# A change to a kernel

A Trainium2 kernel in Tile for eight cores. Each change is traced through the code before it is run; then its result is given, and at the end why.

## The inputs

From the reference program:

~~~python
kernel_name = 'mk_xattn_ffn_d1_seqx_r4_c09d8c'
~~~

The reference program's inputs, by name, type and shape, before any split over the cores:

~~~text
x: bfloat16 [8, 100, 256]
ctx_1024: bfloat16 [8, 361, 256]
L0_ffn_ln1_g: bfloat16 [256]
L0_ffn_ln1_b: bfloat16 [256]
L0_ffn_attn_w: bfloat16 [256, 256]
L0_ffn_ln2_g: bfloat16 [256]
L0_ffn_ln2_b: bfloat16 [256]
L0_ffn_gate_w: bfloat16 [8, 256]
L0_ffn_gate_proj: bfloat16 [8, 1024, 256]
L0_ffn_up_proj: bfloat16 [8, 1024, 256]
L0_ffn_down_proj: bfloat16 [8, 256, 1024]
~~~

## The kernel

This version passes the check below.

~~~python
from concourse import bass, mybir
F32, BF16, U32 = mybir.dt.float32, mybir.dt.bfloat16, mybir.dt.uint32
A = mybir.AluOpType
ACT = mybir.ActivationFunctionType
AP = bass.AP
def input_shard_spec():
    c = ("core_a", "core_b", "hbm")
    return {"x": (c, None, None), "ctx_1024": (c, None, None)}
NT, NS, H, E8, FI = 100, 361, 256, 8, 1024
P, L = 12, 32
W = NT + 2 * (P - 1)
BIG = 1.0e30
def view(t, p0, n, off, dims):
    b = t[p0 : p0 + n]
    return AP(b.tensor, b.offset + off, [list(b.ap[0])] + [list(d) for d in dims])
def kernel(tc, ins, outs):
    nc = tc.nc
    x_in, ctx_in, out = ins["x"], ins["ctx_1024"], outs[0]
    g1_in, b1_in = ins["L0_ffn_ln1_g"], ins["L0_ffn_ln1_b"]
    g2_in, b2_in = ins["L0_ffn_ln2_g"], ins["L0_ffn_ln2_b"]
    aw_in, gw_in = ins["L0_ffn_attn_w"], ins["L0_ffn_gate_w"]
    wg_in, wu_in, wd_in = ins["L0_ffn_gate_proj"], ins["L0_ffn_up_proj"], ins["L0_ffn_down_proj"]
    V, S, G, PE = nc.vector, nc.scalar, nc.gpsimd, nc.tensor
    from contextlib import ExitStack
    with tc.manual_schedule(), ExitStack() as st, ExitStack() as s1:
        sb = st.enter_context(tc.tile_pool(name="sb", bufs=1))
        psM = st.enter_context(tc.psum_pool(name="psM", bufs=3))
        psD = st.enter_context(tc.psum_pool(name="psD", bufs=1))
        sw = s1.enter_context(tc.tile_pool(name="sw", bufs=1))
        wn = s1.enter_context(tc.tile_pool(name="wn", bufs=3))
        rot = s1.enter_context(tc.tile_pool(name="rot", bufs=3))
        psT = s1.enter_context(tc.psum_pool(name="psT", bufs=2))
        psU = s1.enter_context(tc.psum_pool(name="psU", bufs=1))
        xb = sb.tile([NT, H], BF16, name="xb")
        nc.sync.dma_start(out=xb[:], in_=x_in[0])
        cb = sb.tile([128, 3, H], BF16, name="cb")
        nc.scalar.dma_start(out=cb[:, 0:2, :], in_=ctx_in[0, 0:256, :].rearrange("(m r) d -> r m d", r=128))
        G.memset(cb[96:128, 2, :], 0.0)
        nc.sync.dma_start(out=cb[0 : NS - 256, 2, :], in_=ctx_in[0, 256:NS, :])
        jb = sb.tile([128, 512], BF16, name="jb")
        V.memset(jb[:], 0.0)
        pd = psD.tile([128, 512], F32, name="pd")
        def spin(n, w=512):
            for _ in range(n):
                PE.matmul(pd[:, 0:w], lhsT=jb[:, 0:128], rhs=jb[:, 0:w], start=True, stop=True)
        idb = sb.tile([128, 128], BF16, name="idb")
        fib = sb.tile([128, 128], BF16, name="fib")
        idf = sb.tile([128, 128], F32, name="idf")
        for t_, base, step in ((idb, 0, -1), (fib, -127, 1), (idf, 0, -1)):
            V.memset(t_[:], 0.0)
            G.affine_select(out=t_[:], in_=t_[:], compare_op=A.not_equal, fill=1.0, base=base, pattern=[[step, 128]], channel_multiplier=1)
        eps = sb.tile([128, 2], F32, name="eps")
        V.memset(eps[:, 0:1], 1e-5)
        V.memset(eps[:, 1:2], 1e-10)
        warm = sb.tile([128, 1], F32, name="warm")
        S.activation(out=warm[:], in_=eps[:, 0:1], func=ACT.Sqrt)
        ones = sb.tile([128, 128], F32, name="ones")
        V.memset(ones[:], 1.0)
        rw = sw.tile([33, NS], F32, name="rw")
        bb = sw.tile([33, NT], F32, name="bb")
        V.memset(rw[:], 0.0)
        V.memset(rw[32:33, :], 256.0)
        V.memset(bb[:], 0.0)
        V.memset(bb[0:1, :], 1.0)
        Sd = sw.tile([128, 6, W], F32, name="Sd")
        G.memset(Sd[:], BIG)
        R = sw.tile([64, L + 1, W + 1], F32, name="R")
        V.memset(R[:, :, 0:1], BIG)
        for q in (0, 32):
            V.memset(R[q : q + 1, 0, 0:1], 0.0)
        mm = [sb.tile([64, L + 1], F32, name="mm%d" % i) for i in range(2)]
        for t_ in mm:
            V.memset(t_[:, 0:1], 0.0)
        Dd = sw.tile([64, L + 1, W], F32, name="Dd")
        G.memset(Dd[:], BIG)
        gT = sb.tile([128, E8, 2, FI], BF16, name="gT")
        uT = sb.tile([128, E8, 2, FI], BF16, name="uT")
        dT = sb.tile([128, E8, 8, H], BF16, name="dT")
        wts = {}
        def load_weights(i):
            e, n = divmod(i, 3)
            if n < 2:
                wt = wn.tile([128, 8, H], BF16, name="wt")
                nc.sync.dma_start(out=wt[:], in_=(wg_in, wu_in)[n][e].rearrange("(t p) h -> p t h", p=128))
            else:
                wt = wn.tile([128, 2, FI], BF16, name="wd")
                nc.sync.dma_start(out=wt[:], in_=wd_in[e].rearrange("(m p) i -> p m i", p=128))
            wts[i] = wt
        for i in range(2):
            load_weights(i)
        def moments(name, src):
            st6 = sb.tile([NT, 6], F32, name=name + "6")
            mv = sb.tile([NT, 2], F32, name=name + "mv")
            V.bn_stats(out=st6[:], in_=src)
            V.bn_aggr(out=mv[:], in_=st6[:])
            return mv
        def normed(name, src, mv, rs):
            o = sb.tile([NT, H], F32, name=name)
            V.tensor_scalar(out=o[:], in0=src, scalar1=mv[:, 0:1], scalar2=rs, op0=A.subtract, op1=A.mult)
            return o
        NP = 384
        aa = sb.tile([128, 3], F32, name="aa")
        junk = sw.tile([128, 2, H], F32, name="junk")
        cT = sw.tile([128, 2, 2, NP], F32, name="cT")
        xT = sb.tile([128, 2, NT], F32, name="xT")
        mv0 = moments("l0", xb[:])
        r0 = sb.tile([NT, 2], F32, name="r0")
        S.activation(out=r0[:, 0:1], in_=mv0[:, 1:2], func=ACT.Sqrt, bias=eps[0:NT, 0:1])
        S.activation(out=junk[:, 1, :], in_=cb[:, 1, :], func=ACT.Square, accum_out=aa[:, 1:2])
        V.reciprocal(out=r0[:, 0:1], in_=r0[:, 0:1])
        xl = normed("xl", xb[:], mv0, r0[:, 0:1])
        V.tensor_scalar(out=r0[:, 1:2], in0=mv0[:, 1:2], scalar1=r0[:, 0:1], scalar2=r0[:, 0:1], op0=A.mult, op1=A.mult)
        V.scalar_tensor_tensor(out=junk[0 : NS - 256, 0, :], in0=cb[0 : NS - 256, 2, :], scalar=1.0, in1=cb[0 : NS - 256, 2, :], op0=A.mult, op1=A.mult, accum_out=aa[0 : NS - 256, 2:3])
        spin(5)
        pn = psT.tile([128, 8, 128], BF16, name="ps")
        pa = psM.tile([128, 512], F32, name="pm")
        pb = psM.tile([128, 512], F32, name="pm")
        def forward(m):
            for k in range(2):
                PE.transpose(pn[:, 2 * m + k, :], cb[:, m, k * 128 : (k + 1) * 128], idb[:])
        def backward(m, c0, c1, dst, d0):
            n = min(128, NS - 128 * m)
            for k in range(2):
                PE.matmul(dst(k, d0, d0 + c1 - c0), lhsT=cb[0:n, m, k * 128 : (k + 1) * 128], rhs=fib[0:n, 128 - n + c0 : 128 - n + c1], start=True, stop=True)
        def on_a(k, a, b):
            return pa[:, 128 * k + a : 128 * k + b]
        def on_b(k, a, b):
            return pb[:, 256 * k + a : 256 * k + b]
        forward(0)
        backward(2, 0, 105, on_a, 0)
        backward(1, 0, 23, on_a, 105)
        S.copy(out=cT[:, 0, :, 0:128], in_=pn[:, 0:2, :])
        S.copy(out=cT[:, 1, :, 0:128], in_=pa[:, 0:256].rearrange("p (k c) -> p k c", k=2))
        backward(1, 23, 128, on_b, 0)
        backward(0, 0, 128, on_b, 105)
        ps = psM.tile([128, 512], F32, name="pm")
        for k in range(2):
            PE.transpose(ps[:, k * NT : (k + 1) * NT], xl[:, k * 128 : (k + 1) * 128], idf[0:NT, 0:NT])
        PE.transpose(ps[0:1, 2 * NT : 3 * NT], r0[:, 1:2], idf[0:NT, 0:NT])
        V.tensor_scalar(out=xT[:].rearrange("p k c -> p (k c)"), in0=ps[:, 0 : 2 * NT], scalar1=-2.0, scalar2=None, op0=A.mult)
        V.tensor_copy(out=bb[32:33, :], in_=ps[0:1, 2 * NT : 3 * NT])
        S.activation(out=junk[:, 1, :], in_=cb[:, 0, :], func=ACT.Square, accum_out=aa[:, 0:1])
        ps = pd
        for m in (2, 1, 0):
            n = min(128, NS - 128 * m)
            PE.transpose(ps[0:1, 128 * m : 128 * m + n], aa[0:n, m : m + 1], idf[0:n, 0:n])
        S.copy(out=rw[0:1, :], in_=view(ps, 0, 1, NS - 1, [[-1, NS]]))
        S.copy(out=cT[:, 1, :, 128:NS], in_=pb[:].rearrange("p (k c) -> p k c", k=2)[:, :, 0 : NS - 128])
        for m in range(3):
            n = min(128, NS - 128 * m)
            nq = -(-n // 32)
            sc = aa[0:n, m : m + 1]
            pf = psM.tile([128, 512], F32, name="pm")
            pr = psM.tile([128, 512], F32, name="pm")
            for dr, ps in ((0, pf), (1, pr)):
                for k in range(2):
                    PE.matmul(ps[0:n, 0:NT], lhsT=cT[:, dr, k, 128 * m : 128 * m + n], rhs=xT[:, k, :], start=(k == 0), stop=False)
                q = 32 * (1 - dr)
                PE.matmul(ps[0:n, 0:NT], lhsT=rw[q:33, 128 * m : 128 * m + n], rhs=bb[q:33, :], start=False, stop=True)
            d2 = rot.tile([128, NT], F32, name="d2")
            if m == 2:
                S.activation(out=d2[0:n, :], in_=pf[0:n, 0:NT], func=ACT.Relu, bias=sc)
            else:
                V.tensor_scalar(out=d2[0:n, :], in0=pf[0:n, 0:NT], scalar1=sc, scalar2=0.0, op0=A.add, op1=A.max)
            for q in range(nq):
                p = 4 * m + q
                w = min(32, n - 32 * q)
                S.activation(out=Sd[32 * q : 32 * q + w, m, 2 * p : 2 * p + NT], in_=d2[32 * q : 32 * q + w, :], func=ACT.Sqrt)
            if m == 0:
                forward(1)
                forward(2)
                S.copy(out=cT[:, 0, :, 128:NP], in_=pn[:, 2:6, :].rearrange("p (m k) c -> p k m c", k=2))
            for q in range(nq):
                p = 4 * m + q
                w = min(32, n - 32 * q)
                dst, src = Sd[32 * q : 32 * q + w, 3 + m, 2 * p : 2 * p + NT], view(pr, 32 * q, w, NT - 1, [[-1, NT]])
                if m == 2:
                    S.activation(out=dst, in_=src, func=ACT.Relu)
                else:
                    V.tensor_scalar(out=dst, in0=src, scalar1=0.0, scalar2=None, op0=A.max)
            S.activation(out=Sd[0:n, 3 + m, 8 * m : 8 * m + 106], in_=Sd[0:n, 3 + m, 8 * m : 8 * m + 106], func=ACT.Sqrt)
            for dr in range(2):
                (nc.sync, nc.scalar)[dr].dma_start(out=Dd[32 * dr + 4 * m : 32 * dr + 4 * m + 4, 1 : L + 1, 8 * m : W], in_=Sd[:, 3 * dr + m, 8 * m : W])
        awn = sw.tile([128, 2, H], BF16, name="awn")
        G.dma_start(out=awn[:], in_=aw_in.rearrange("(m r) d -> r m d", r=128))
        gb = sb.tile([128, 4, 2], BF16, name="gb")
        for n, a in enumerate((g1_in, b1_in, g2_in, b2_in)):
            G.dma_start(out=gb[:, n, :], in_=a.rearrange("(k p) -> p k", p=128), allow_slow_non_contiguous=True)
        gwn = sb.tile([8, H], BF16, name="gwn")
        G.dma_start(out=gwn[:], in_=gw_in[:])
        nid = sw.tile([128, 128, 2], F32, name="nid")
        nan_ = sw.tile([128, 128, 2], F32, name="nan_")
        for t_, base, step in ((nid, 0, -1), (nan_, -127, 1)):
            G.memset(t_[:], 0.0)
            G.affine_select(out=t_[:], in_=t_[:], compare_op=A.not_equal, fill=-1.0, base=base, pattern=[[step, 128], [0, 2]], channel_multiplier=1)
        nid, nan_ = (t_[:].rearrange("p c b -> p (c b)") for t_ in (nid, nan_))
        NJ = NT - 1
        Dg = sb.tile([NT, NT + 1], F32, name="Dg")
        DgC = sb.tile([NT, NT + 1], F32, name="DgC")
        for t_ in (Dg, DgC):
            G.memset(t_[:], 0.0)
        G.affine_select(out=Dg[:], in_=Dg[:], compare_op=A.not_equal, fill=-1.0, base=-NJ, pattern=[[1000, NT + 1]], channel_multiplier=1)
        G.affine_select(out=Dg[:], in_=Dg[:], compare_op=A.not_equal, fill=float(2 * NS - 2), base=-NJ - NT, pattern=[[1, NT + 1]], channel_multiplier=1)
        irow = sb.tile([128, 3], F32, name="irow")
        G.iota(irow[:], pattern=[[256, 3]], base=0, channel_multiplier=2, allow_small_or_imprecise_dtypes=True)
        Rt = sb.tile([NJ, 2, NS + 1], F32, name="Rt")
        G.memset(Rt[:, :, 0:1], BIG)
        ic = sb.tile([NT, 1], F32, name="ic")
        G.memset(ic[:], float(2 * NS - 2))
        it8 = sb.tile([NT, 8], F32, name="it8")
        G.iota(it8[:], pattern=[[1, 8]], base=0, channel_multiplier=0, allow_small_or_imprecise_dtypes=True)
        gbf = sb.tile([128, 4, 2], F32, name="gbf")
        G.tensor_copy(out=gbf[:], in_=gb[:])
        awT = sb.tile([128, 2, H], F32, name="awT")
        gwT = sb.tile([128, 2, 8], F32, name="gwT")
        b1b = sb.tile([128, 2, NT], F32, name="b1b")
        brow = sb.tile([NT, H], F32, name="brow")
        wg_ = sb.tile([128, 2, H], F32, name="wg_")
        cmean = sb.tile([128, H], F32, name="cmean")
        def small_a():
            ps = psT.tile([128, 8, 128], BF16, name="ps")
            for k in range(2):
                for m in range(2):
                    PE.transpose(ps[:, 2 * k + m, :], awn[:, m, k * 128 : (k + 1) * 128], idb[:])
                PE.transpose(ps[:, 4 + k, 0:8], gwn[:, k * 128 : (k + 1) * 128], idb[0:8, 0:8])
            S.copy(out=awT[:].rearrange("p k c -> p (k c)"), in_=ps[:, 0:4, :].rearrange("p m c -> p (m c)"))
            S.copy(out=gwT[:], in_=ps[:, 4:6, 0:8])
            for k in range(2):
                G.tensor_scalar(out=b1b[:, k, :], in0=ones[:, 0:NT], scalar1=gbf[:, 1, k : k + 1], scalar2=None, op0=A.mult)
            for k in range(2):
                G.tensor_scalar(out=wg_[:, k, :], in0=awT[:, k, :], scalar1=gbf[:, 0, k : k + 1], scalar2=None, op0=A.mult)
        def small_b():
            ps = psM.tile([128, 512], F32, name="pm")
            for k in range(2):
                PE.matmul(ps[0:NT, 0:H], lhsT=b1b[:, k, :], rhs=awT[:, k, :], start=(k == 0), stop=(k == 1))
            S.copy(out=brow[:], in_=ps[0:NT, 0:H])
            ps = psM.tile([128, 512], F32, name="pm")
            for k in range(2):
                PE.matmul(ps[:, 0:H], lhsT=ones[:], rhs=wg_[:, k, :], start=(k == 0), stop=(k == 1))
            S.mul(out=cmean[:], in_=ps[:, 0:H], mul=1.0 / H)
            for k in range(2):
                G.tensor_tensor(out=wg_[:, k, :], in0=wg_[:, k, :], in1=cmean[:], op=A.subtract)
        def turn(i, hf):
            e, n = divmod(i, 3)
            wt = wts[i]
            ps = psT.tile([128, 8, 128], BF16, name="ps")
            if n < 2:
                for it in range(8):
                    PE.transpose(ps[:, it, :], wt[:, it, hf * 128 : (hf + 1) * 128], idb[:])
                dst = (gT, uT)[n][:, e, hf, :]
            else:
                for it in range(4):
                    for m in range(2):
                        PE.transpose(ps[:, 2 * it + m, :], wt[:, m, (4 * hf + it) * 128 : (4 * hf + it + 1) * 128], idb[:])
                dst = dT[:, e, 4 * hf : 4 * hf + 4, :].rearrange("p i c -> p (i c)")
            S.copy(out=dst, in_=ps[:].rearrange("p m c -> p (m c)"))
        U = [psU.tile([128, 512], F32, name="U%d" % b) for b in range(2)]
        UN = 2 * NS - 1
        CE, CH = 2 * (NS - 256) - 1, 512
        for b in range(2):
            PE.matmul(U[b][0:NJ, :], lhsT=jb[:, 0:NJ], rhs=jb[:], start=True, stop=False)
        Rm = sw.tile([128, 4, 106], F32, name="Rm")
        Ru = sw.tile([128, 4, NT], F32, name="Ru")
        up = [31] + list(range(31))
        def crossings(lhsT, rhs, o, last=False):
            n = rhs.shape[1]
            for i, (lo, hi, dst, to) in enumerate(((CE, CH, U[0], 0), (0, CE, U[1], UN - CH), (CH, UN, U[1], 0))):
                a, e = max(o, lo), min(o + n, hi)
                if a < e:
                    PE.matmul(dst[0:NJ, a - lo + to : e - lo + to], lhsT=lhsT, rhs=rhs[:, a - o : e - o], start=False, stop=last and i < 2)
        EL = [(8, 2, 32), (10, 1, 32), (11, 1, NS - 11 * L)]
        Em = [sw.tile([2 * g * w, NT + 2 * g - 2], F32, name="Em%d" % i) for i, (p, g, w) in enumerate(EL)]
        Eu = [sw.tile([2 * g * w, NT], F32, name="Eu%d" % i) for i, (p, g, w) in enumerate(EL)]
        ce = sb.tile([NJ, 4, 8], F32, name="ce")
        cu = sb.tile([NJ, 2, 8], U32, name="cu")
        Ucen, Uedge = U[0][0:NJ, 0 : CH - CE], U[1][0:NJ, 0 : UN - CH + CE]
        for c in range(W):
            if c >= 2:
                V.stream_shuffle(out=Dd[:, 0, c : c + 1], in_=R[:, L, c - 1 : c], mask=up)
            mt = mm[c % 2]
            V.tensor_tensor(out=mt[:, 1 : L + 1], in0=R[:, 1 : L + 1, c], in1=R[:, 0:L, c], op=A.min)
            scan = V.tensor_tensor_scan(out=R[:, :, c + 1], data0=mt[:], data1=Dd[:, :, c], initial=BIG, op0=A.min, op1=A.add)
            if c == 0:
                small_a()
            if c == 4:
                small_b()
            if c % 2 == 0 and c < 96:
                i, hf = divmod(c // 2, 2)
                if hf == 0 and i + 2 < 24:
                    load_weights(i + 2)
                turn(i, hf)
            for m in range(2):
                if c != 105 + 8 * m:
                    continue
                for dr in (1, 0):
                    nc.sync.dma_start(out=Rm[:, 2 * dr + m, :], in_=R[32 * dr + 4 * m : 32 * dr + 4 * m + 4, 1 : L + 1, 1 + 8 * m : 107 + 8 * m])
                for q in range(4):
                    G.tensor_copy(out=Ru[32 * q : 32 * q + 32, m, :], in_=Rm[32 * q : 32 * q + 32, m, 2 * q : 2 * q + NT])
                    S.copy(out=Ru[32 * q : 32 * q + 32, 2 + m, 0:NJ], in_=view(Rm, 32 * q, 32, (2 + m) * 106 + 2 * q + NJ - 1, [[-1, NJ]]))
            for m in range(2):
                if c == 113 + 8 * m:
                    crossings(Ru[:, m, 0:NJ], nid, 256 * m)
                    crossings(Ru[:, 2 + m, 0:NJ], nan_, 2 * (NS - 128 * m - 128) - 1, m == 1)
            for i, (p, g, w) in enumerate(EL):
                if c == NT - 1 + 2 * (p + g - 1):
                    def lanes(p0, n, step):
                        r = R[p0 : p0 + 1, 1:2, 1 + 2 * p : 2 + 2 * p]
                        return AP(r.tensor, r.offset, [[step * r.ap[0][0], n], [W + 1, w], [1, NT + 2 * g - 2]])
                    if g == 1:
                        nc.sync.dma_start(out=Em[i][:], in_=lanes(p, 2, 32))
                    else:
                        for dr in (1, 0):
                            nc.sync.dma_start(out=Em[i][64 * dr : 64 * dr + 64, :], in_=lanes(32 * dr + p, 2, 1))
            if c >= W - 24:
                tick = PE.matmul(pd[:, 0:440], lhsT=jb[:, 0:128], rhs=jb[:, 0:440], start=True, stop=True)
                tc.add_manual_dep(tick.ins, scan.ins.name, mybir.DependencyInfo(mybir.DependencyClass.Sync, mybir.DependencyReason.DATA), reason="pace")
        V.max(out=ce[:, 0, :], in_=Ucen)
        V.max_index(out=cu[:, 0, :], in_max=ce[:, 0, :], in_values=Ucen)
        spin(1)
        for q in range(2):
            S.copy(out=Eu[0][32 * q : 32 * q + 32, :], in_=Em[0][32 * q : 32 * q + 32, 2 * q : 2 * q + NT])
            G.tensor_copy(out=Eu[0][64 + 32 * q : 96 + 32 * q, 0:NJ], in_=view(Em[0], 64 + 32 * q, 32, 2 * q + NJ - 1, [[-1, NJ]]))
        crossings(Eu[0][:, 0:NJ], nid[:, 0:128], 512)
        crossings(Eu[0][:, 0:NJ], nan_[:, 0:128], 2 * (NS - 320) - 1)
        V.tensor_scalar(out=ce[:, 2, 0:1], in0=cu[:, 0, 0:1], scalar1=float(CE), scalar2=None, op0=A.add)
        V.tensor_scalar(out=DgC[0:NJ, 1:NT], in0=idf[0:NJ, 0:NJ], scalar1=ce[:, 2, 0:1], scalar2=None, op0=A.mult)
        S.copy(out=Eu[1][:, 0:NJ], in_=view(Em[1], 0, 64, NJ - 1, [[-1, NJ]]))
        crossings(Em[1][:, 0:NJ], nid[0:64, 0:64], 640)
        crossings(Eu[1][:, 0:NJ], nan_[0:64, 128:192], 2 * (NS - 352) - 1)
        S.copy(out=Eu[2][:, 0:NJ], in_=view(Em[2], 0, 18, NJ - 1, [[-1, NJ]]))
        crossings(Em[2][:, 0:NJ], nid[0:18, 0:18], 704)
        crossings(Eu[2][:, 0:NJ], nan_[0:18, 221:238], 0, True)
        V.max(out=ce[:, 1, :], in_=Uedge)
        V.max_index(out=cu[:, 1, :], in_max=ce[:, 1, :], in_values=Uedge)
        V.tensor_tensor(out=ce[:, 2, 1:2], in0=ce[:, 1, 0:1], in1=ce[:, 0, 0:1], op=A.is_gt)
        V.tensor_scalar(out=ce[:, 2, 2:3], in0=cu[:, 1, 0:1], scalar1=float(UN - CH), scalar2=float(-UN), op0=A.is_ge, op1=A.mult)
        V.tensor_scalar(out=ce[:, 2, 3:4], in0=cu[:, 1, 0:1], scalar1=ce[:, 2, 0:1], scalar2=float(CH), op0=A.subtract, op1=A.add)
        V.tensor_scalar(out=ce[:, 2, 4:5], in0=ce[:, 2, 2:3], scalar1=ce[:, 2, 3:4], scalar2=ce[:, 2, 1:2], op0=A.add, op1=A.mult)
        V.scalar_tensor_tensor(out=Dg[0:NJ, 1:NT], in0=idf[0:NJ, 0:NJ], scalar=ce[:, 2, 4:5], in1=DgC[0:NJ, 1:NT], op0=A.mult, op1=A.add)
        for n in range(2):
            ps = psT.tile([128, 512], F32, name="ps")
            for r0_, r, w in ((0, Ru[:, 0, :], 128), (128, Ru[:, 1, :], 128), (256, Eu[0][0:64, :], 64), (320, Em[1][0:32, :], 32), (352, Em[2][0 : NS - 352, :], NS - 352)):
                PE.matmul(ps[0:NJ, r0_ : r0_ + w], lhsT=r[:, n : n + NJ], rhs=idf[0:w, 0:w], start=True, stop=True)
            S.copy(out=Rt[:, n, 1 : NS + 1], in_=ps[0:NJ, 0:NS])
        hi2 = sb.tile([NJ, 1], F32, name="hi2")
        hii = sb.tile([NJ, 1], mybir.dt.int32, name="hii")
        val = sb.tile([NJ, 2], F32, name="val")
        flag = sb.tile([1, 2], mybir.dt.int32, name="flag")
        def steps():
            cmp, nx, i2 = pools[2:]
            cd, cu_, cl = Rt[:, 0, 0:NS], Rt[:, 1, 0:NS], Rt[:, 0, 1 : NS + 1]
            G.iota(i2[:], pattern=[[2, NS]], base=0, channel_multiplier=0, allow_small_or_imprecise_dtypes=True)
            G.tensor_tensor(out=ic[0:NJ, :], in0=ce[:, 2, 4:5], in1=ce[:, 2, 0:1], op=A.add)
            V.tensor_tensor(out=cmp[:, 0, :], in0=cu_, in1=cd, op=A.is_lt)
            yield
            V.tensor_tensor(out=cmp[:, 2, :], in0=cd, in1=cl, op=A.is_le)
            yield
            V.tensor_tensor(out=cmp[:, 1, :], in0=cu_, in1=cl, op=A.is_le)
            G.tensor_tensor(out=cmp[:, 1, :], in0=cmp[:, 1, :], in1=cmp[:, 0, :], op=A.mult)
            G.tensor_tensor(out=cmp[:, 0, :], in0=cmp[:, 0, :], in1=cmp[:, 2, :], op=A.mult)
            G.tensor_tensor(out=cmp[:, 0, :], in0=cmp[:, 2, :], in1=cmp[:, 0, :], op=A.subtract)
            G.tensor_tensor(out=nx[:], in0=cmp[:, 1, :], in1=i2[:], op=A.mult)
            G.tensor_tensor(out=nx[:], in0=i2[:], in1=nx[:], op=A.subtract)
            G.tensor_tensor(out=nx[:], in0=nx[:], in1=cmp[:, 0, :], op=A.subtract)
            yield
            shifted()
            yield
            hn = NS // 2
            V.tensor_tensor_scan(out=nx[:, 0:hn], data0=cmp[:, 1, 0:hn], data1=nx[:, 0:hn], initial=0.0, op0=A.mult, op1=A.add)
            yield
            V.tensor_tensor_scan(out=nx[:, hn:NS], data0=cmp[:, 1, hn:NS], data1=nx[:, hn:NS], initial=nx[:, hn - 1 : hn], op0=A.mult, op1=A.add)
            yield
            gathered()
            yield
            V.tensor_tensor(out=val[:, 1:2], in0=val[:, 0:1], in1=ic[0:NJ, :], op=A.not_equal)
            yield
            counted(0)
        def shifted():
            PE.matmul(pd[0:NJ, 0:1], lhsT=idf[0:NT, 1:NT], rhs=ic[:], start=True, stop=True)
            V.tensor_copy(out=hii[:], in_=pd[0:NJ, 0:1])
            V.tensor_scalar(out=hii[:], in0=hii[:], scalar1=1022, scalar2=None, op0=A.bitwise_and)
            V.tensor_copy(out=hi2[:], in_=hii[:])
        def gathered():
            cmp, nx, i2 = pools[2:]
            V.scalar_tensor_tensor(out=cmp[:, 0, :], in0=i2[:], scalar=hi2[:], in1=nx[:], op0=A.is_equal, op1=A.mult, accum_out=val[:, 0:1])
        def counted(n):
            PE.matmul(pd[0:1, 8:9], lhsT=ones[0:NJ, 0:1], rhs=val[:, 1:2], start=True, stop=True)
            V.tensor_copy(out=flag[:, n : n + 1], in_=pd[0:1, 8:9])
        checking = steps()
        pools = []
        ob = sb.tile([NT, H], BF16, name="ob")
        def rest(first):
            def sp(n):
                if first:
                    spin(n)
            def between():
                if first:
                    next(checking, None)
            ps = psM.tile([128, 512], F32, name="pm")
            PE.matmul(ps[:, 0 : NT + 1], lhsT=ones[0:NT, :], rhs=Dg[:], start=True, stop=True)
            sp(3)
            mk = sb.tile([128, 2, 3, NT], BF16, name="mk")
            V.tensor_tensor(out=mk[:, 1], in0=view(ps, 0, 128, 0, [[0, 3], [1, NT]]), in1=view(irow, 0, 128, 0, [[1, 3], [0, NT]]), op=A.is_gt)
            pe = psM.tile([128, 512], F32, name="pm")
            for m in range(3):
                V.scalar_tensor_tensor(out=mk[:, 0, m, :], in0=ps[:, 1 : NT + 1], scalar=irow[:, m : m + 1], in1=mk[:, 1, m, :], op0=A.is_ge, op1=A.subtract)
                PE.matmul(pe[0:NT, 0:H], lhsT=mk[:, 0, m, :], rhs=cb[:, m, :], start=(m == 0), stop=(m == 2))
            if first:
                s1.close()
                pools.append(st.enter_context(tc.tile_pool(name="rot2", bufs=3)))
                pools.append(st.enter_context(tc.psum_pool(name="psG", bufs=2)))
                late = st.enter_context(tc.tile_pool(name="late", bufs=1))
                pools.append(late.tile([NJ, 3, NS], F32, name="cmp"))
                pools.append(late.tile([NJ, NS], F32, name="nx"))
                pools.append(late.tile([NJ, NS], F32, name="i2"))
            between()
            ps = pe
            x1 = sb.tile([NT, H], F32, name="x1")
            V.tensor_tensor(out=x1[:], in0=ps[0:NT, 0:H], in1=xb[:], op=A.add)
            rot, psG = pools[:2]
            def transposed(src):
                ps = psM.tile([128, 512], F32, name="pm")
                for k in range(2):
                    PE.transpose(ps[:, k * NT : (k + 1) * NT], src[:, k * 128 : (k + 1) * 128], idf[0:NT, 0:NT])
                return ps
            sp(2)
            ps = transposed(x1[:])
            sp(2)
            x1T = sb.tile([128, 2, NT], F32, name="x1T")
            S.copy(out=x1T[:].rearrange("p k c -> p (k c)"), in_=ps[:, 0 : 2 * NT])
            mv1 = moments("l1", x1[:])
            r1 = sb.tile([NT, 2], F32, name="r1")
            S.activation(out=r1[:, 0:1], in_=mv1[:, 1:2], func=ACT.Sqrt, bias=eps[0:NT, 0:1])
            S.activation(out=r1[:, 1:2], in_=mv1[:, 1:2], func=ACT.Sqrt, bias=eps[0:NT, 1:2], scale=1.0 + 1e-5)
            between()
            V.reciprocal(out=r1[:], in_=r1[:])
            xn = normed("xn", x1[:], mv1, r1[:, 0:1])
            V.tensor_tensor(out=xn[:], in0=xn[:], in1=brow[:], op=A.add)
            ps = psM.tile([128, 512], F32, name="pm")
            for k in range(2):
                PE.matmul(ps[0:NT, 0:H], lhsT=x1T[:, k, :], rhs=wg_[:, k, :], start=(k == 0), stop=(k == 1))
            h = sb.tile([NT, H], F32, name="h")
            V.scalar_tensor_tensor(out=h[:], in0=ps[0:NT, 0:H], scalar=r1[:, 1:2], in1=xn[:], op0=A.mult, op1=A.add)
            acc = sb.tile([NT, H], F32, name="acc")
            G.tensor_tensor(out=acc[:], in0=x1[:], in1=h[:], op=A.add)
            mv3 = moments("l3", h[:])
            r3 = sb.tile([NT, 2], F32, name="r3")
            S.activation(out=r3[:, 0:1], in_=mv3[:, 1:2], func=ACT.Sqrt, bias=eps[0:NT, 0:1])
            S.activation(out=warm[0:NT, :], in_=r3[:, 0:1], func=ACT.Silu)
            V.reciprocal(out=r3[:, 1:2], in_=r3[:, 0:1])
            zn = normed("zn", h[:], mv3, r3[:, 1:2])
            between()
            sp(8)
            zt = []
            for k in range(2):
                ps = psM.tile([128, 512], F32, name="pm")
                PE.transpose(ps[:, 0:NT], zn[:, k * 128 : (k + 1) * 128], idf[0:NT, 0:NT])
                zt.append(ps[:, 0:NT])
            tb = sb.tile([128, 2, NT], BF16, name="tb")
            tT = sb.tile([128, 2, NT], F32, name="tT")
            for o in (tb, tT):
                V.tensor_scalar(out=o[:, 0, :], in0=zt[0], scalar1=gbf[:, 2, 0:1], scalar2=gbf[:, 3, 0:1], op0=A.mult, op1=A.add)
                S.activation(out=o[:, 1, :], in_=zt[1], func=ACT.Identity, scale=gbf[:, 2, 1:2], bias=gbf[:, 3, 1:2])
            ats = {}
            def expand(e, hf):
                if hf == 0:
                    ats[e] = rot.tile([128, 8, NT], BF16, name="at")
                pg = psG.tile([128, 4, NT], F32, name="pg")
                pu = psG.tile([128, 4, NT], F32, name="pu")
                for dst, src in ((pg, gT), (pu, uT)):
                    for i in range(4):
                        it = 4 * hf + i
                        for k in range(2):
                            PE.matmul(dst[:, i, :], lhsT=src[:, e, k, it * 128 : (it + 1) * 128], rhs=tb[:, k, :], start=(k == 0), stop=(k == 1))
                sg = rot.tile([128, 4, NT], BF16, name="sg")
                S.activation(out=sg[:], in_=pg[:], func=ACT.Silu)
                V.tensor_tensor(out=ats[e][:, 4 * hf : 4 * hf + 4, :], in0=pu[:], in1=sg[:], op=A.mult)
            def contract(e):
                last = e == E8 - 1
                w = H // 2 if last else H
                for c0 in range(0, H, w):
                    po = psM.tile([128, 512], F32, name="pm")
                    for it in range(8):
                        PE.matmul(po[0:NT, 0:w], lhsT=ats[e][:, it, :], rhs=dT[:, e, it, c0 : c0 + w], start=(it == 0), stop=(it == 7))
                    V.scalar_tensor_tensor(out=(ob if last else acc)[:, c0 : c0 + w], in0=po[0:NT, 0:w], scalar=comb[:, e : e + 1], in1=acc[:, c0 : c0 + w], op0=A.mult, op1=A.add)
            expand(0, 0)
            ps = psM.tile([128, 512], F32, name="pm")
            for k in range(2):
                PE.matmul(ps[0:NT, 0:8], lhsT=tT[:, k, :], rhs=gwT[:, k, :], start=(k == 0), stop=(k == 1))
            lg = sb.tile([NT, 8], F32, name="lg")
            V.tensor_copy(out=lg[:], in_=ps[0:NT, 0:8])
            mx = sb.tile([NT, 8], F32, name="mx")
            mi = sb.tile([NT, 8], U32, name="mi")
            V.max_with_indices(out_max=mx[:], out_indices=mi[:], in_=lg[:])
            dv = sb.tile([NT, 1], F32, name="dv")
            V.tensor_tensor(out=dv[:], in0=mx[:, 0:1], in1=mx[:, 1:2], op=A.subtract)
            mif = sb.tile([NT, 8], F32, name="mif")
            V.tensor_copy(out=mif[:], in_=mi[:])
            expand(0, 1)
            th = sb.tile([NT, 1], F32, name="th")
            w12 = sb.tile([NT, 2], F32, name="w12")
            S.activation(out=th[:], in_=dv[:], func=ACT.Tanh, scale=0.5)
            V.tensor_scalar(out=w12[:, 0:1], in0=th[:], scalar1=0.5, scalar2=0.5, op0=A.mult, op1=A.add)
            V.tensor_scalar(out=w12[:, 1:2], in0=th[:], scalar1=-0.5, scalar2=0.5, op0=A.mult, op1=A.add)
            c1 = sb.tile([NT, 8], F32, name="c1")
            c2 = sb.tile([NT, 8], F32, name="c2")
            comb = sb.tile([NT, 8], F32, name="comb")
            for i, c in enumerate((c1, c2)):
                V.tensor_scalar(out=c[:], in0=it8[:], scalar1=mif[:, i : i + 1], scalar2=w12[:, i : i + 1], op0=A.is_equal, op1=A.mult)
            V.tensor_tensor(out=comb[:], in0=c1[:], in1=c2[:], op=A.add)
            for e in range(1, E8):
                expand(e, 0)
                if e < E8 - 1:
                    contract(e - 1)
                expand(e, 1)
                between()
            contract(E8 - 2)
            contract(E8 - 1)
        rest(True)
        for _ in checking:
            pass
        def repair(n):
            for _ in range(n):
                V.tensor_copy(out=ic[0:NJ, :], in_=val[:, 0:1])
                shifted()
                gathered()
        amiss = nc.values_load(flag[0:1, 0:1], min_val=0, max_val=NJ)
        with tc.If(amiss > 0, preferred_fallthrough_block=False):
            repair(16)
            V.tensor_tensor(out=val[:, 1:2], in0=val[:, 0:1], in1=ic[0:NJ, :], op=A.not_equal)
            counted(1)
            still = nc.values_load(flag[0:1, 1:2], min_val=0, max_val=NJ)
            with tc.If(still > 0):
                repair(NJ - 16)
            V.tensor_scalar(out=Dg[0:NJ, 1:NT], in0=idf[0:NJ, 0:NJ], scalar1=val[:, 0:1], scalar2=None, op0=A.mult)
            rest(False)
        every = sb.tile([NT, E8, H], BF16, name="every")
        with tc.collective(replica_groups=[list(range(8))], shared_outs=[every[:]], sems=1) as cc:
            (recv,) = cc.sems
            cc.remote_dma_broadcast_einops(every[:], ob[:], remote_sem=recv, repeat="R p f -> S p R f")
            cc.wait_inc(recv, 16, acquire=[every[:]])
        nc.sync.dma_start(out=out.rearrange("b t h -> t b h"), in_=every[0:NT])
~~~

## The check

Each version is built for the chip and then run in the instruction-level simulator with its race detector on. The run must end, and the outputs must be finite and agree with the reference within bounds. A version can fail by a data race, a semaphore race, a deadlock, NaN or inf, wrong values, a read of memory that it has not written, or a refusal by the build. The simulator fills memory that was never written with NaN and refuses most reads of bytes that still belong to an earlier tile. Tile gives a tile its slot at its first write; tiles of one tag take their slots in the order in which the code first writes them, while other ready work may be reordered; a deadlock over slots is found when the kernel is built.

## Change 1, to the kernel above

~~~diff
--- before.py
+++ after.py
@@ -284,6 +284,7 @@
                 small_a()
             if c == 4:
                 small_b()
+                S.activation(out=warm[:], in_=eps[:, 0:1], func=ACT.Silu)
             if c % 2 == 0 and c < 96:
                 i, hf = divmod(c // 2, 2)
                 if hf == 0 and i + 2 < 24:
@@ -430,10 +431,10 @@
             S.copy(out=x1T[:].rearrange("p k c -> p (k c)"), in_=ps[:, 0 : 2 * NT])
             mv1 = moments("l1", x1[:])
             r1 = sb.tile([NT, 2], F32, name="r1")
-            S.activation(out=r1[:, 0:1], in_=mv1[:, 1:2], func=ACT.Sqrt, bias=eps[0:NT, 0:1])
-            S.activation(out=r1[:, 1:2], in_=mv1[:, 1:2], func=ACT.Sqrt, bias=eps[0:NT, 1:2], scale=1.0 + 1e-5)
+            V.tensor_scalar(out=r1[:, 1:2], in0=mv1[:, 1:2], scalar1=1.0 + 1e-5, scalar2=1e-10, op0=A.mult, op1=A.add)
+            G.tensor_scalar(out=r1[:, 0:1], in0=mv1[:, 1:2], scalar1=1e-5, scalar2=-0.5, op0=A.add, op1=A.pow)
+            G.tensor_scalar(out=r1[:, 1:2], in0=r1[:, 1:2], scalar1=-0.5, scalar2=None, op0=A.pow)
             between()
-            V.reciprocal(out=r1[:], in_=r1[:])
             xn = normed("xn", x1[:], mv1, r1[:, 0:1])
             V.tensor_tensor(out=xn[:], in0=xn[:], in1=brow[:], op=A.add)
             ps = psM.tile([128, 512], F32, name="pm")
@@ -442,12 +443,10 @@
             h = sb.tile([NT, H], F32, name="h")
             V.scalar_tensor_tensor(out=h[:], in0=ps[0:NT, 0:H], scalar=r1[:, 1:2], in1=xn[:], op0=A.mult, op1=A.add)
             acc = sb.tile([NT, H], F32, name="acc")
-            G.tensor_tensor(out=acc[:], in0=x1[:], in1=h[:], op=A.add)
             mv3 = moments("l3", h[:])
             r3 = sb.tile([NT, 2], F32, name="r3")
-            S.activation(out=r3[:, 0:1], in_=mv3[:, 1:2], func=ACT.Sqrt, bias=eps[0:NT, 0:1])
-            S.activation(out=warm[0:NT, :], in_=r3[:, 0:1], func=ACT.Silu)
-            V.reciprocal(out=r3[:, 1:2], in_=r3[:, 0:1])
+            G.tensor_scalar(out=r3[:, 1:2], in0=mv3[:, 1:2], scalar1=1e-5, scalar2=-0.5, op0=A.add, op1=A.pow)
+            G.tensor_tensor(out=acc[:], in0=x1[:], in1=h[:], op=A.add)
             zn = normed("zn", h[:], mv3, r3[:, 1:2])
             between()
             sp(8)
~~~

### Trace

1. The hunks in order.
   - Hunk 1: in the column loop at `c == 4`, after `small_b()`, adds `S.activation(out=warm[:], in_=eps[:, 0:1], func=ACT.Silu)`. It touches `warm` [128,1] and `eps`, both in pool `sb`.
   - Hunk 2: in `rest`, two ScalarE Sqrt activations into `r1` and one V.reciprocal become one V.tensor_scalar (mult, add) on `r1[:, 1:2]`, a G.tensor_scalar (add, pow) into `r1[:, 0:1]`, and a G.tensor_scalar (pow) in place on `r1[:, 1:2]`.
   - Hunk 3: Sqrt, the warm Silu and reciprocal on `r3` become one G.tensor_scalar (add, pow) into `r3[:, 1:2]`; `acc`'s G add moves after it.
   - No PSUM bank, tag, explicit semaphore or shape changes.

2. Hunk 1, operands. `eps[:, 0:1]` is written by `V.memset(eps[:, 0:1], 1e-5)` on all 128 partitions before first use. `warm` was first written by the startup Sqrt. Output and input are [128,1] F32 in SBUF, legal for ScalarE. The result, Silu(1e-5), is finite and nobody reads `warm`. The write-after-write is on one engine and inside Tile's tracking.

3. Does any Sqrt follow the new Silu, so that a table set matters to values? The `Sd` Sqrts come before the column loop; inside the loop, besides the new Silu, ScalarE does only copies and the `S.mul` of `small_b`. `small_b` uses `S.copy` and `S.mul`. In `rest`, Sqrt is now gone; Identity, Silu and Tanh remain. The Trainium skill's ScalarE page says the back end puts a load before every activation that needs one, so sets change cost only.

4. Is order under `tc.manual_schedule()` at risk? Instructions go in written order per engine. At c=4 ScalarE runs the copy and the mul of `small_b`, the Silu, then `turn(2, 0)`'s copy. The Silu waits on nothing pending, so it closes no cycle.

5. Hunk 2, values. Old `r1[:, 0]` was 1/sqrt(var + 1e-5); new is (var + 1e-5)^-0.5. Old `r1[:, 1]` was 1/sqrt(var·(1+1e-5) + 1e-10), because `eps[:, 1:2]` holds 1e-10; new V op gives var·(1+1e-5)+1e-10, then pow -0.5. Both match. The base is positive: variance is nonnegative and the addend positive.

6. Hunk 2, first reads. `r1[:, 1:2]` is written by V before G reads it in place; `r1[:, 0:1]` is written by G from `mv1`, written by V.bn_aggr. Readers: `normed("xn", ..., r1[:, 0:1])` and the `h` op with `scalar=r1[:, 1:2]`, both on V. The removed reciprocal was the former link from ScalarE to V; now G to V is a RAW on the tile, tracked through the access history. V→G for the column 1 base is likewise tracked.

7. Is G's tensor_scalar with `pow` legal? GpSimd has `tensor_scalar` with pointer scalars in `small_a` already, but `A.pow` appears nowhere else in the kernel. All operands are F32 in SBUF, [100,1], starting at partition 0, no PSUM. The Trainium skill does not say whether GpSimd implements pow, nor forbid it. `scalar2=None` with one op is the form used elsewhere. This stays the residual risk.

8. `between()` at that place issues a checking step between the G ops and `normed`. With first=True, the calls go: the first does iota, `ic`, and the first compare; this one does `cmp[:, 2, :]` on V. The G queue before r1 holds `i2` iota and the `ic` add, both with inputs ready (`ce`, pool allocation). No G-to-V cycle: the `ic` add reads `ce`, written by V long before.

9. Third call sits after `zn`: V compare, then six G tensor ops. These come after G's r3 pow and `acc` in queue order, so `zn` does not wait behind them. `acc` reads `x1`, `h`; first read of `acc` is in `contract(0)`, after it in the code. The move is a swap of two independent G ops.

10. Hunk 3, values: `r3[:, 1:2]` = (var+1e-5)^-0.5, equal to the old pair. `r3[:, 0:1]` is now unwritten; is it read? `normed("zn", h[:], mv3, r3[:, 1:2])` reads column 1 alone, and the dropped warm Silu was the other reader. So no unwritten byte is read.

11. `rest(False)` inside the If reruns the same code with new `sb.tile` calls of the same names, as for `r1`, `mv1` and `r3` before. The count of tiles is unchanged, each still written first in the same place relative to others. `warm` is no longer touched in `rest`, which drops one cross-block dependency.

12. Pow rounding against reciprocal-of-table-Sqrt: differences at fp32 scale. They reach `h` and the gate logits; a top-2 flip would need a near tie, and the DTW path, chosen earlier from `r0`, is untouched.

13. Forecast: the riskiest new access is G's in-place pow on `r1[:, 1:2]` between two V instructions, closed by `V.scalar_tensor_tensor(... scalar=r1[:, 1:2] ...)` being a tracked RAW. The remaining doubt is the legality of pow on GpSimd. A pass is expected.

Verdict before the run: it passes the check (chance of passing: 85 in 100).

### Result

The version was refused by the build.

~~~text
AssertionError: tensor_scalar on nc.gpsimd: op0=add and op1=pow must each be one of bypass, add, subtract, mult, max, min, is_equal, is_gt, is_ge, is_le, is_lt, the Pool engine's TENSOR_SCALAR op set (neuron-cc: NCC_IXCG966 "Instruction engine check failed (Pool)"; a bit-vector op pair is a Vector-engine-only form there, NCC_IBIR766). not_equal and the bit-vector ops run on nc.vector.tensor_scalar; divide, pow, mod and abs_max on neither engine's tensor_scalar
~~~

## Trying a fix

Step 7 left open whether GpSimd's `tensor_scalar` takes `pow`; the build refuses `op0=add`, `op1=pow`. The message rules `pow` out on both engines, which condemns all three `A.pow` lines, `r3` included. The repair must supply reciprocal square roots without ScalarE's Sqrt; Heron steps with `V.reciprocal` do so for `r1` and `r3`.

~~~diff
--- before.py
+++ after.py
@@ -99,4 +99,14 @@
             V.tensor_scalar(out=o[:], in0=src, scalar1=mv[:, 0:1], scalar2=rs, op0=A.subtract, op1=A.mult)
             return o
+        def rsqrt(name, r):
+            hv = sb.tile([NT, r.shape[1]], F32, name=name + "hv")
+            qt = sb.tile([NT, r.shape[1]], F32, name=name + "qt")
+            V.tensor_scalar(out=hv[:], in0=r, scalar1=0.5, scalar2=None, op0=A.mult)
+            V.tensor_scalar(out=r, in0=r, scalar1=0.5, scalar2=0.5, op0=A.mult, op1=A.add)
+            for _ in range(10):
+                V.reciprocal(out=qt[:], in_=r)
+                V.tensor_tensor(out=qt[:], in0=qt[:], in1=hv[:], op=A.mult)
+                V.scalar_tensor_tensor(out=r, in0=r, scalar=0.5, in1=qt[:], op0=A.mult, op1=A.add)
+            V.reciprocal(out=r, in_=r)
         NP = 384
         aa = sb.tile([128, 3], F32, name="aa")
@@ -433,6 +443,6 @@
             r1 = sb.tile([NT, 2], F32, name="r1")
             V.tensor_scalar(out=r1[:, 1:2], in0=mv1[:, 1:2], scalar1=1.0 + 1e-5, scalar2=1e-10, op0=A.mult, op1=A.add)
-            G.tensor_scalar(out=r1[:, 0:1], in0=mv1[:, 1:2], scalar1=1e-5, scalar2=-0.5, op0=A.add, op1=A.pow)
-            G.tensor_scalar(out=r1[:, 1:2], in0=r1[:, 1:2], scalar1=-0.5, scalar2=None, op0=A.pow)
+            V.tensor_scalar(out=r1[:, 0:1], in0=mv1[:, 1:2], scalar1=1e-5, scalar2=None, op0=A.add)
+            rsqrt("r1", r1[:])
             between()
             xn = normed("xn", x1[:], mv1, r1[:, 0:1])
@@ -446,5 +456,6 @@
             mv3 = moments("l3", h[:])
             r3 = sb.tile([NT, 2], F32, name="r3")
-            G.tensor_scalar(out=r3[:, 1:2], in0=mv3[:, 1:2], scalar1=1e-5, scalar2=-0.5, op0=A.add, op1=A.pow)
+            V.tensor_scalar(out=r3[:, 1:2], in0=mv3[:, 1:2], scalar1=1e-5, scalar2=None, op0=A.add)
+            rsqrt("r3", r3[:, 1:2])
             G.tensor_tensor(out=acc[:], in0=x1[:], in1=h[:], op=A.add)
             zn = normed("zn", h[:], mv3, r3[:, 1:2])
~~~

Every op used already stands in the kernel on VectorE, so no `pow` remains. Starting at (1 + v) / 2, ten Heron steps reach about fp32 precision for v between roughly 2e-5 and 5e4. The four tiles add a few bytes per partition and are released like `mv1` before `rest(False)`. The risks are a variance outside that range, a gate near-tie, or another build rule that the refusal hid; all look small. Chance of passing: 86 in 100.

The patched version passed the check.

The run confirms that the build accepts both `rsqrt` calls and that the outputs stay within bounds; the patched version was not run on a chip. The patch cures the fault. It gives up the Pool placement: each call puts 33 instructions on VectorE. Variances outside the forecast's range are not proven, nor is the Silu hunk by itself. Restoring Sqrt with `V.reciprocal` would also avoid `pow`, but would undo the change's removal of Sqrt from `rest`.

## Why change 1 failed

The rule comes from the message: on `nc.gpsimd`, each op of a `tensor_scalar` has to belong to the Pool engine's own list. The message names no shape, dtype or memory as a reason. Before the change the kernel had no such power op: it took the root with a Sqrt activation on ScalarE and inverted it with `V.reciprocal`.

On a chip. The build refuses this version, so no program exists and nothing reaches a chip.

The trace in hindsight. Step 7 asked the deciding question and then forecast past it. It noted that `A.pow` "appears nowhere else in the kernel" and left it as "the residual risk". No line supported legality: the `G.tensor_scalar` calls in `small_a` use only `A.mult`, so they vouch for the instruction form and not for `pow`. The original kernel's route through Sqrt and `V.reciprocal` was a hint, not proof; the Pool op set itself is stated in the message.

Step 13 then named the in-place RAW as the riskiest access, although an ordering question cannot arise for an instruction that is refused.

Step 4 has a slip: at `c == 4`, `divmod(c // 2, 2)` gives (1, 0), so the call is `turn(1, 0)`, not `turn(2, 0)`. It does not affect the result. Step 10 calls the warm Silu the other reader of `r3[:, 0:1]`, but the dropped `V.reciprocal(out=r3[:, 1:2], in_=r3[:, 0:1])` read it too; both are gone, so its conclusion stands. Step 11 says that each tile is still first written in the same place relative to the others, but the first write of `acc` moves from before those of `mv3` and `r3` to after them; these are tiles of different names, and the refusal does not turn on it.

The algebra of steps 5 and 10 holds. The `pow` form itself never ran; the patched version, which aims at the same inverse roots by iteration, passed the check.

To carry over. When a change moves arithmetic to `nc.gpsimd.tensor_scalar`, check each of op0 and op1 against that engine's op set; an earlier call with `A.mult` does not show that `A.pow` is accepted. Moving the op to `nc.vector.tensor_scalar` would not help here, since the message rules `pow` out there too.
